# A change to a kernel

A Trainium2 kernel in raw Bass. Each change is traced through the code before it is run; then its result is given, and at the end why.

## The inputs

From the reference program:

~~~python
kernel_name = 'mk_hybrid_d1_jaxref_r8_85aea2'
~~~

The reference program's inputs, by name, type and shape:

~~~text
L0_attn_a_x: float32 [1, 2048, 256]
L0_attn_a_Wq: float32 [256, 256]
L0_attn_a_Wk: float32 [256, 256]
L0_attn_a_Wv: float32 [256, 256]
L0_attn_a_Wo: float32 [256, 256]
L0_attn_a_bo: float32 [256]
L0_attn_b_wq_w: float32 [256, 256]
L0_attn_b_wq_b: float32 [256]
L0_attn_b_wk_w: float32 [256, 256]
L0_attn_b_wk_b: float32 [256]
L0_attn_b_wkl_w: float32 [256, 64]
L0_attn_b_wkl_b: float32 [64]
L0_attn_b_wv_w: float32 [256, 256]
L0_attn_b_wv_b: float32 [256]
L0_attn_b_wvl_w: float32 [256, 64]
L0_attn_b_wvl_b: float32 [64]
L0_attn_b_upk_w: float32 [16, 64, 16]
L0_attn_b_upk_b: float32 [16, 16]
L0_attn_b_upv_w: float32 [16, 64, 16]
L0_attn_b_upv_b: float32 [16, 16]
L0_attn_b_wo_w: float32 [256, 256]
L0_attn_b_wo_b: float32 [256]
L0_ffn_gate_w: float32 [64, 256]
L0_ffn_gu_w: float32 [64, 128, 256]
L0_ffn_dp_w: float32 [64, 256, 64]
L0_ffn_sh_gate_w: float32 [64, 256]
L0_ffn_sh_up_w: float32 [64, 256]
L0_ffn_sh_down_w: float32 [256, 64]
L0_ffn_sh_gate1_w: float32 [1, 256]
~~~

## The kernel

This version passes the check below. Parts that the changes do not touch are left out, as marked.

~~~python
from contextlib import ExitStack
import numpy as np
import concourse.bass as bass
from concourse import mybir
F32 = mybir.dt.float32
F32R = mybir.dt.float32r
BF16 = mybir.dt.bfloat16
F16 = mybir.dt.float16
I32 = mybir.dt.int32
U32 = mybir.dt.uint32
ALU = mybir.AluOpType
ACT = mybir.ActivationFunctionType
AX = mybir.AxisListType
P = 128
S = 2048
E = 256
T = S // P
KC = E // P
QB = 512
NB = S // QB
TPB = QB // P
# ... lines 22 to 27 left out
Q_PLACES, K_PLACES = (slice(0, 2), slice(2, 3)), (slice(0, 3, 2), slice(1, 2))
TERMS = 3
HALF = P // 2
ROW_BIAS = TERMS * D
ROW_MAX = [ROW_BIAS + 2, ROW_BIAS]
# ... lines 33 to 42 stand in the diff
EI = 64
TOPK = 8
GC = NEXP + 2
# ... lines 46 to 55 left out
NRING, NOUT, NBUF, NFETCH = 5, 2, 2, 3
# ... lines 57 to 61 left out
EARLY = 4
# ... lines 63 to 68 left out
W_OFF, NWB = {}, 0
# ... lines 70 to 72 left out
NWA = W_OFF["kl"]
# ... lines 74 to 96 left out
def core_plan():
    SIGNAL, ROWS_BACK, LOAD, CYCLE = 45, 2600, 12000, 2.3
# ... lines 99 to 110 left out
    for g, b in BLOCKS:
        contexts.append(("ctx", g, b))
        if g == G - 1:
# ... lines 114 to 118 left out
    issue = pe = dve = act = pool = 0.0
    mode = None
    began, ended = [0.0, 0.0], [0.0, 0.0]
# ... lines 122 to 128 stand in the diff
        return QB - P * max(0, j - TPB * b)
    def ready(item):
        kind, g = item[0], item[1]
        bank = max_bank_free[uses % NMAX]
        if kind == "max":
            return max(bank, loaded[g]) if g in loaded else None
        if kind == "turn":
            return max(bank, reduced[item[1:]]) if item[1:] in reduced else None
# ... lines 137 to 148 left out
        if (item[4], 1) not in exps:
# ... lines 150 to 162 left out
    while any(at[k] < len(s) for k, s in enumerate(streams)):
        best = None
        for k, s in enumerate(streams):
            if at[k] < len(s):
                when = ready(s[at[k]])
                if when is not None:
                    same = mode == "halves" and s[at[k]][0] in ("max", "qk")
# ... lines 170 to 173 left out
        item = streams[k][at[k]]
# ... lines 175 to 177 left out
        mode = "halves" if kind in ("max", "qk") else kind
        if kind == "max":
            _, g, b, number = item
# ... lines 181 to 186 left out
            dve += 152 + QB / 0.96
            max_bank_free[uses % NMAX] = dve + 50
            uses += 1
            if number == len(bank_items(b)) - 1:
                dve += 300
                reduced[g, b] = dve + 50
        elif kind == "turn":
            issue = pe = whole(start + TURN)
            dve = max(dve, pe + SIGNAL) + 600
# ... lines 196 to 203 stand in the diff
            max_bank_free[uses % NMAX] = dve + 50
            uses += 1
            if g == G - 1:
                contexts_at["ctx", item[2]] = dve + 50
        elif kind == "turn_ctx":
# ... lines 209 to 211 left out
            max_bank_free[uses % NMAX] = dve + 50
# ... lines 213 to 221 left out
        elif kind == "qk":
            _, g, b, j, p, e = item
# ... lines 224 to 228 left out
            exp_bank_free[scored % 2] = act + 50
            scored += 1
            exps[e, p] = act + 50
# ... lines 232 to 239 stand in the diff
            pe = whole(start + 136 + 4 * n / CYCLE)
            issue = start + 500
            products[e] = pe + SIGNAL
            if j == TPB * (b + 1) - 1:
                act = max(act, pe + SIGNAL) + 600
                summed[g, b] = pv_bank_free = act + 50
                plan.append(("out", g, b))
# ... lines 247 to 251 left out
def expert_plan():
    LAND, STORED, LOADED, SIGNAL, BEHIND = 2.4, 3.2, 6.0, 0.15, 2.5
# ... lines 254 to 357 left out
        for k, (engine, items) in enumerate(streams):
# ... lines 359 to 367 left out
        engine, items = streams[k]
        item = items[at[k]]
# ... lines 370 to 375 left out
def build(nc, A, parts="afbf"):
# ... lines 377 to 379 left out
    with ctx:
        def sem(name):
            return ctx.enter_context(nc.semaphore(name))
        def tile(name, shape, dt=F32, stack=ctx):
            return stack.enter_context(nc.sbuf_tensor(f"{name}_t", shape, dt))
        exp_banks = [ctx.enter_context(nc.psum_tensor(f"exp_banks{i}", [P, 2, QB], F32)) for i in range(2)]
        late_banks = [ctx.enter_context(nc.psum_tensor(f"late_banks{i}", [P, 2, QB], F32)) for i in range(2)]
        max_banks = [late_banks[i // 2][:, i % 2, :] for i in range(NMAX)]
# ... lines 388 to 405 left out
        chunk_max = tile("chunk_max", [P, NB, GH, TPB, NCHUNK])
        attend = ExitStack()
# ... lines 408 to 456 stand in the diff
        neg_hi = tile("neg_hi", [GH * TPB, 2, P], F32R, core)
        neg_lo = tile("neg_lo", [GH * TPB, 2, P], F32R, core)
        sums = tile("sums", [P, 2, QB], F32, core)
        inv_den = tile("inv_den", [P, 2, TPB * GH], F32, core)
        core.close()
        attend.close()
        moe = ExitStack()
        weights = tile("weights", [P, NEXP * EW], F32, moe)
        temps = ExitStack()
# ... lines 466 to 489 left out
        places = tile("places", [P, 2], F32, temps)
        diagonal = tile("diagonal", [P, 2, P], F32, temps)
        earlier = tile("earlier", [NEXP, NEXP], F32, temps)
# ... lines 493 to 519 left out
        x_in = [sem(f"x_in{b}") for b in range(NB)]
# ... lines 521 to 535 left out
        xn_done = sem("xn_done")
        product = sem("product")
        hi_done = sem("hi_done")
# ... lines 539 to 546 stand in the diff
        chunks_set = sem("chunks_set")
        neg_high = sem("neg_high")
        neg_in = sem("neg_in")
        qk_product = sem("qk_product")
# ... lines 551 to 564 left out
        rows_out = sem("rows_out")
        routed = sem("routed")
# ... lines 567 to 613 left out
        def count_units(sem_of, count):
            for _ in range(count):
                freed_count[sem_of] += 1
                freed.append((sem_of, freed_count[sem_of]))
# ... lines 618 to 640 left out
        def wait_all_freed(engine, u):
            for of in (bank_free, bank_eased):
                if any(sem_of is of for sem_of, _ in freed[0:u]):
                    engine.wait_ge(of, max(count for sem_of, count in freed[0:u] if sem_of is of))
# ... lines 645 to 649 left out
        for layer in range(2):
# ... lines 651 to 655 left out
        for item in plan:
# ... lines 657 to 659 left out
        def sq_exp(layer, g, b, j, p):
            return layer * SQ + sq_of["qk", g, b, j, p, e_of[0, g, b, j]]
        mu_of = {}
        for item in plan:
            if item[0] in ("max", "turn", "ctx", "turn_ctx", "project"):
                mu_of[item] = len(mu_of)
        MU = len(mu_of)
# ... lines 667 to 670 left out
        FRESH_LOADS, LOADS = (4, 2), (6, 4)
# ... lines 672 to 683 left out
        def fetches_of(f, n):
            return f * (PAIRS + OTHER_FROM) + n + min(n, OTHER_FROM)
        def ring_uses(m):
# ... lines 687 to 694 stand in the diff
            uses = [32 * c for c in ([0] * max(NSTAGE) if layer == 0 else
                                     [len(range(i, NB * len(STAGED), NSTAGE[0])) for i in range(max(NSTAGE))])]
            for n in range(NB * len(STAGED)):
                place, name = n // len(STAGED), STAGED[n % len(STAGED)]
                stage = n % NSTAGE[layer]
                parts_of[layer, name, place] = stage, uses[stage]
                uses[stage] += 32
            if layer == 0:
                parts_out = [uses]
            else:
                parts_out.append(uses)
        def bias_col(name, m=0, rows=slice(0, P)):
            return bias_cols[rows, bias_of_col[name] + m:bias_of_col[name] + m + 1]
        def project_bias(layer, name):
            return None if layer == 0 else bias_col("q" if name[0] == "Q" else "upk", int(name[1]))
        block = ctx.enter_context(nc.Block())
        def experts_dma(sp, f, last, store):
            def load_weights(c):
                cols = slice(W_SPLITS[c] * EW, W_SPLITS[c + 1] * EW)
                sp.dma_start(weights[:, cols], A["experts"][:, cols]).then_inc(weights_in[c], 16)
            sp.dma_start(g_raw, A["router"]).then_inc(g_in, 16)
            sp.dma_start(sh_weights, A["experts"][:, NEXP * EW:(NEXP + 1) * EW]).then_inc(shared_in, 16)
            sp.wait_ge(max_free, (f + 1) * MU)
            load_weights(0)
            for i, b in enumerate(order_of["f", f]):
                sp.wait_ge(xn_done, T * norm_of["f", f] + (i + 1) * TPB)
                sp.dma_start(token_rows[f][b * QB:(b + 1) * QB, :].rearrange("(t p) e -> p t e", p=P),
# ... lines 722 to 730 stand in the diff
                if n == LAST_LOAD:
                    sp.wait_ge(weights_done, 2 * f + 1)
                    load_weights(EARLY + 2)
# ... lines 734 to 737 left out
            if last:
                for i, b in enumerate(MIDDLE):
# ... lines 740 to 742 left out
        def _(sp):
# ... lines 744 to 750 left out
            for b in range(NB):
                sp.dma_start(x[:, b * TPB:(b + 1) * TPB, :], block_of(A["x"], b)).then_inc(x_in[b], 16)
                if b == 0:
                    sp.dma_start(w_raw[:, 0:NWA], A["w_a"]).then_inc(w_in, 16)
# ... lines 755 to 763 left out
            for i, part in enumerate((slope_hi, slope_lo)):
                sp.dma_start(slope_parts[i, :, :].rearrange("h (k c) -> h k c", k=P // H),
                             part[:, :].bitcast(F32)).then_inc(const_out, 16)
            def attention(kind, layer):
# ... lines 768 to 770 left out
                    load_bias_rows(sp)
                    sp.dma_start(w_post_raw[:, :], A["w_b_post"]).then_inc(wpost_in, 16)
                def load_fresh(s):
# ... lines 774 to 783 stand in the diff
                        row = hh * HALF
                        for operand, rows in ((Qp[s], q_rows), (Kp[s], k_rows)):
                            of_half = rows[features, :, cols].rearrange("(p h d) r s -> h (d r) p s", p=2, h=2)[hh]
                            sp.dma_start(operand[row:row + ROW_BIAS, :, cols].bitcast(F32), of_half).then_inc(done, 16)
                        if layer == 0:
                            heads = slice(GH * g + 2 * hh, GH * g + 2 * hh + 2)
                            sp.dma_start(Kp[s][row + ROW_BIAS:row + ROW_BIAS + 2, :, cols].bitcast(F32),
# ... lines 791 to 797 stand in the diff
                        stage, _ = parts_of[layer, name, place]
# ... lines 799 to 805 stand in the diff
                            sp.dma_start(to, copies).then_inc(part_out[stage], 16)
# ... lines 807 to 832 stand in the diff
                else:
                    experts_dma(sp, n, (kind, n) == phases[-1], store)
            sp.wait_ge(x_out, 16 * NB)
        pool_norms = {3 * NG: (0, 1), 3 * NG + 38: (2,)}
        def inverse_std(pool, n, place):
            if n < len(phases):
                b = order_of[phases[n]][place]
                tiles = slice(b * TPB, (b + 1) * TPB)
                pool.wait_ge(aggr_done, n * T + (place + 1) * TPB)
                pool.tensor_scalar(var_eps[:, tiles], mean_var[:, tiles, 1], EPS, None, ALU.add).then_inc(eps_done, 1)
                pool.wait_ge(eps_done, n * NB + place + 1)
                pool.tensor_tensor(rstd[:, tiles], var_eps[:, tiles], minus_half[:, :].broadcast_to([P, TPB]), ALU.pow)\
                    .then_inc(rstd_done, 1)
        def experts_pool(pool, f):
            pool.wait_ge(max_free, (f + 1) * MU)
# ... lines 848 to 875 left out
            pool.wait_ge(rows_out, 16 * NB * (f + 1))
            pool.wait_ge(shared_gated, NSHARED * (f + 1))
            for m in range(GATHERS):
# ... lines 879 to 887 left out
                before = m - NRING
                if 0 <= before < 2 * NG:
                    pool.wait_ge(tile_turned, f * 2 * NG + before + 1)
                elif before >= 0:
                    pool.wait_ge(combined, f * 2 * NG + before - 2 * NG + 1)
# ... lines 893 to 904 left out
        def _(pool):
# ... lines 906 to 924 left out
            def attention(kind, layer):
# ... lines 926 to 946 left out
                pool.memset(values[:, :, :, D:2 * D], 0.0).then_inc(values_set, 1)
                pool.wait_ge(values_set, 2 * layer + 1)
                pool.memset(values[:, :, :, D:D + 1], 1.0).then_inc(values_set, 1)
                if layer == 0:
                    for a in range(2):
                        for to in range(2):
                            rows, of = slice(to * HALF, (to + 1) * HALF), slice(a * HALF, (a + 1) * HALF)
                            pool.wait_ge(ident_ready, 2 + 4 * a + 2 * to)
                            pool.tensor_copy(ident16[rows, a, :], ident[of, :]).then_inc(ident_ready, 1)
                            pool.wait_ge(ident_ready, 3 + 4 * a + 2 * to)
                            pool.tensor_copy(cut16[rows, a, :], cut[of, :]).then_inc(ident_ready, 1)
# ... lines 958 to 968 left out
                for item in plan:
                    if item[0] == "pv" and item[3] >= TPB * item[2]:
                        _, g, b, j, _ = item
                        e, off = e_of[layer, g, b, j], P * (j - TPB * b)
                        triangle = probs[:, e % NP, :, off:off + P]
                        pool.wait_ge(exp_done, sq_exp(layer, g, b, j, 1) + 1)
# ... lines 975 to 984 left out
        def experts_act(act, f):
            for i in range(KC * NB):
# ... lines 987 to 989 left out
                act.activation(plain_xT[:, k, b * QB:(b + 1) * QB], BANK[u % NBANK], ACT.Copy).then_inc(bank_eased, 1)
            act.wait_ge(logits_out, NB * (f + 1))
# ... lines 992 to 1004 left out
            for n in range(NSHARED):
# ... lines 1006 to 1009 left out
                for side in range(2):
                    rows = slice(side * EI, (side + 1) * EI)
                    act.activation(ring[rows, n % 2, :], BANK[n % 2][EI:P, 0:PW], ACT.Copy).then_inc(shared_up, 1)
# ... lines 1013 to 1021 left out
            for kind, n in scalar_plan:
                if kind == "fetch":
# ... lines 1024 to 1030 left out
                    if j % 2 == 0:
                        _, experts = nc.values_load_multi_w_load_instructions(
# ... lines 1033 to 1040 left out
                elif kind == "store":
# ... lines 1042 to 1048 left out
                    act.activation(tokensT[:, 0:KC * SLOTS].rearrange("p (k s) -> p k s", k=KC)[:, :, at * P:(at + 1) * P],
                                   turn_bank(n).rearrange("p (k c) -> p k c", k=KC),
                                   ACT.Copy).then_inc(tile_stored, 1)
# ... lines 1052 to 1056 left out
                elif kind == "out":
# ... lines 1058 to 1061 left out
                    act.activation(outs[:, out % NOUT, :, :].rearrange("p b (s c) -> p s b c", s=2),
                                   down_banks(n).rearrange("p s (b c) -> p s b c", b=2), ACT.Copy).then_inc(out_ready, 1)
        @block.scalar
        def _(act):
            def high_part(u, dst, bias=None, rows=slice(0, P)):
                act.wait_ge(product, u + 1)
                bank = BANK[u % NBANK][rows, :]
                if bias is None:
                    act.activation(dst, bank, ACT.Copy).then_inc(hi_done, 1)
                else:
                    act.activation(dst, bank, ACT.Identity, bias=bias).then_inc(hi_done, 1)
            def plain_part(u, dst, bias=None, rows=slice(0, P)):
                act.wait_ge(product, u + 1)
                bank = BANK[u % NBANK][rows, :]
                if bias is None:
                    act.activation(dst, bank, ACT.Copy).then_inc(bank_eased, 1)
                else:
                    act.activation(dst, bank, ACT.Identity, bias=bias).then_inc(bank_eased, 1)
            def attention(kind, layer):
# ... lines 1081 to 1083 left out
                for step, place in SEQUENCE[layer]:
                    if step == "turn":
# ... lines 1086 to 1091 left out
                        if layer == 0 and place == 0:
                            act.wait_ge(consts_in, 32)
                            act.activation(slope_hi[:, :], slope_raw[:, :], ACT.Copy).then_inc(slopes_ready, 1)
                        continue
                    for name, _ in PROJECT[layer]:
                        if name == "V":
                            continue
                        u = unit_of[layer, name, place]
                        if name in STAGED:
# ... lines 1101 to 1107 stand in the diff
                        else:
                            rows = LAT_OF[name]
# ... lines 1110 to 1115 stand in the diff
                        e = e_of[layer, g, b, j]
                        off = P * max(0, j - TPB * b)
                        sq = layer * SQ + sq_of[item]
                        act.wait_ge(qk_product, sq + 1)
                        if e >= NP:
                            act.wait_ge(pv_done, e - NP + 1)
                        act.activation(probs[:, e % NP, 2 * p:2 * p + 2, off:QB], exp_banks[sq % 2][:, :, off:QB],
                                       ACT.Exp, scale=D ** -0.5).then_inc(exp_done, 1)
                    elif item[0] == "out":
                        _, g, b = item
                        n = block_no(layer, g, b)
                        act.wait_ge(pv_done, e_of[layer, g, b, TPB * (b + 1) - 1] + 1)
                        if n % (G * NB) >= 2:
                            before = BLOCKS[BLOCKS.index((g, b)) - 2]
                            act.wait_ge(max_product, layer * MU + mu_of["ctx", before[0], before[1]] + 1)
                        act.activation(sums[:, n % 2, :], pv_banks[n % NPV][:, :], ACT.Copy).then_inc(sums_out, 1)
# ... lines 1132 to 1138 stand in the diff
                    attention(kind, n)
                else:
                    experts_act(act, n)
        def experts_pe(pe, f, turn, bank_of):
            phase = ("f", f)
            def router(i):
                b, bank = order_of[phase][i], BANK[i]
                wait_freed(pe, route_turn[f] + KC * (i + 1) - 1)
                for t in range(TPB):
                    for k in range(KC):
                        cols = slice((b * TPB + t) * P, (b * TPB + t + 1) * P)
                        last = pe.matmul(bank[:, t * GC:(t + 1) * GC], plain_xT[:, k, cols], g_raw[:, k * GC:(k + 1) * GC],
                                         start=k == 0, stop=k == KC - 1)
                last.then_inc(routed, 1)
# ... lines 1153 to 1160 left out
            def shared_gate_up(n):
                at = f * NSHARED + n
                if n == 0:
                    pe.wait_ge(shared_in, 16 * (f + 1))
                    pe.wait_ge(logits_out, NB * (f + 1))
# ... lines 1166 to 1243 left out
            for kind, n in tensor_plan:
# ... lines 1245 to 1259 left out
                elif kind == "gate_up":
# ... lines 1261 to 1271 left out
                    if j % 2 == 0:
                        _, starts = nc.values_load_multi_w_load_instructions(
# ... lines 1274 to 1304 left out
        def _(pe):
# ... lines 1306 to 1309 left out
            def three_passes(out, stationary, moving, chunks, start=True, stop=True):
                order = [(k, a, c) for k in range(chunks) for a, c in ((0, 0), (0, 1), (1, 0))]
# ... lines 1312 to 1326 left out
            def project_split(place):
# ... lines 1328 to 1330 left out
                for name, _ in PROJECT[0]:
# ... lines 1332 to 1334 left out
                    if name == "V":
                        for pair in range(2):
                            token_pair(bank_of(u + pair), pair, lambda a, k, t: xT[:, place % 2, a, k, t * P:(t + 1) * P],
                                       lambda c, k: weight((w_hi, w_lo)[c], w, k, slice(0, E)), KC).then_inc(product, 1)
# ... lines 1339 to 1376 left out
            def token_pair(bank, pair, stationary, moving, chunks):
                for t in range(2):
                    last = three_passes(bank[:, t * E:(t + 1) * E], lambda a, k: stationary(a, k, 2 * pair + t),
                                        moving, chunks)
                return last
            def max_bank(n):
                if n >= NMAX:
                    pe.wait_ge(max_free, n - NMAX + 1)
                return max_banks[n % NMAX]
            def attention(kind, layer):
# ... lines 1387 to 1394 left out
                        project_plain(place)
                wait_all_freed(pe, core_unit[layer])
# ... lines 1397 to 1415 stand in the diff
                        for p, r, c in parts:
                            begin, end = end, end + part_width(b, r, c)
                            t, rows = b * TPB + r, slice(hh * HALF, hh * HALF + (ROW_BIAS + 2 if layer == 0 else ROW_BIAS))
                            last = pe.matmul(bank[:, begin:end], Qp[s][rows, p, t * P:(t + 1) * P],
                                             Kp[s][rows, p, c * QB:c * QB + end - begin], start=True, stop=c < b)
                            if c == b:
                                rows = slice(hh * HALF, (hh + 1) * HALF)
# ... lines 1423 to 1426 left out
                    elif item[0] == "turn":
                        _, g, b = item
                        n = block_no(layer, g, b)
                        bank = max_bank(layer * MU + mu_of[item])
                        pe.wait_ge(neg_done, n + 1)
                        pe.transpose(bank[0:GH * TPB, 0:P], neg_max[:, n % 2, :, :].rearrange("p h t -> p (h t)"),
                                     ident[:, :]).then_inc(max_product, 1)
                    elif item[0] == "qk":
                        _, g, b, j, p, _ = item
# ... lines 1436 to 1447 left out
                        last.then_inc(qk_product, 1)
                    elif item[0] == "pv":
                        _, g, b, j, _ = item
# ... lines 1451 to 1455 left out
                        pe.wait_ge(exp_done, sq_exp(layer, g, b, j, 1) + 1)
# ... lines 1457 to 1463 left out
                    elif item[0] == "ctx":
                        _, g, b = item
# ... lines 1466 to 1471 left out
                    elif item[0] == "turn_ctx":
                        _, b, k = item
                        bank = max_bank(layer * MU + mu_of[item])
                        pe.wait_ge(max_free, layer * MU + mu_of["ctx", G - 1, b] + 1)
# ... lines 1476 to 1479 left out
                    elif item[0] == "project":
                        i = item[1]
# ... lines 1482 to 1488 stand in the diff
            for kind, n in phases:
                if kind != "f":
# ... lines 1491 to 1493 left out
        def experts_dve(dve, f, statistics, normalise, projection):
            phase = ("f", f)
            def logits_of(i):
                b = order_of[phase][i]
                dve.wait_ge(routed, NB * f + i + 1)
# ... lines 1499 to 1512 left out
            def exponents():
                dve.wait_ge(top_done, HT * (2 * f + 2))
                for h in range(2):
                    tiles = slice(HALVES[h].start, HALVES[h].stop)
                    dve.tensor_tensor(route[h][:, :, :], logits[:, tiles, 0:NEXP],
                                      top[:, tiles, 0:1].broadcast_to([P, HT, NEXP]), ALU.subtract).then_inc(soft_step, 1)
            def counted(h):
# ... lines 1520 to 1530 left out
                dve.tensor_tensor(spare[:, :], tally[:, :], block_rows[:, :], ALU.subtract).then_inc(count_step, 1)
# ... lines 1532 to 1571 left out
            def block_table(h, sums):
# ... lines 1573 to 1575 left out
                dve.tensor_reduce(places[:, 0:1], past[:, 0, :], AX.X, ALU.add).then_inc(place_step, 1)
                dve.tensor_tensor(past[:, 1, :], sums[:, NEXP:2 * NEXP], past[:, 0, :], ALU.mult).then_inc(place_step, 1)
                dve.wait_ge(place_step, step + 3)
                dve.tensor_reduce(places[:, 1:2], past[:, 1, :], AX.X, ALU.add).then_inc(place_step, 1)
# ... lines 1580 to 1584 left out
                for c in range(2):
                    dve.wait_ge(place_step, step + 5 + c)
                    dve.tensor_scalar(diagonal[:, c, :], ident[:, :], places[:, c:c + 1], None, ALU.mult).then_inc(place_step, 1)
# ... lines 1588 to 1620 left out
            dve.wait_ge(logits_out, NB * f + 2)
# ... lines 1622 to 1625 left out
            dve.wait_ge(logits_out, NB * (f + 1))
# ... lines 1627 to 1673 left out
            for kind, n in vector_plan:
# ... lines 1675 to 1692 left out
                elif kind == "other":
# ... lines 1694 to 1699 left out
                    if j % 2 == 0:
                        _, experts = nc.values_load_multi_w_load_instructions(
# ... lines 1702 to 1744 left out
        def _(dve):
# ... lines 1746 to 1754 left out
            def normalise(phase, b):
                n = norm_of.get(phase, -1) + 1
                if n < len(phases):
                    dve.wait_ge(rstd_done, n * NB + order_of[phases[n]].index(b) + 1)
                    xn = xn_route if phases[n][0] == "f" else xn_project
                    for t in range(b * TPB, (b + 1) * TPB):
                        dve.tensor_scalar(xn[:, t, :], x[:, t, :], mean_var[:, t, 0:1], rstd[:, t:t + 1],
                                          ALU.subtract, ALU.mult).then_inc(xn_done, 1)
            def low_part(u, hi_no, lo, hi, bias=None, rows=slice(0, P)):
                dve.wait_ge(hi_done, hi_no + 1)
                bank = BANK[u % NBANK][rows, :]
                if bias is None:
                    dve.tensor_tensor(lo, bank, hi.bitcast(F32), ALU.subtract).then_inc(bank_free, 1)
                else:
                    dve.scalar_tensor_tensor(out=lo, in0=bank, scalar=bias, in1=hi.bitcast(F32),
                                             op0=ALU.add, op1=ALU.subtract).then_inc(bank_free, 1)
            def project_steps(layer):
                for step, place in SEQUENCE[layer]:
                    if step == "turn":
                        u, n = unit_of[layer, "T", place], hi_of[layer, "T", place]
                        for k in range(KC if layer == 0 else 0):
                            low_part(u + k, n + k, xT[:, place % 2, 1, k, :], xT[:, place % 2, 0, k, :])
                            yield
                        continue
                    for name, _ in PROJECT[layer]:
# ... lines 1780 to 1786 stand in the diff
                            for pair in range(2):
                                dve.wait_ge(product, u + pair + 1)
                                for t in range(2):
                                    bank = BANK[(u + pair) % NBANK][:, t * E:(t + 1) * E].rearrange("p (h d) -> p h d", h=H)
                                    tile_no = order_of["ab"[layer], layer][place] * TPB + 2 * pair + t
                                    dst = values[:, tile_no, :, 0:D]
# ... lines 1793 to 1799 left out
            def attention(kind, layer, projection):
# ... lines 1801 to 1807 left out
                begun = set()
                for item in plan:
                    if item[0] == "max":
                        _, g, b, number = item
                        bn = block_no(layer, g, b)
                        mu = layer * MU + mu_of[item]
# ... lines 1814 to 1822 stand in the diff
                        if parts[0][1:] == parts[-1][1:]:
                            _, r, c = parts[0]
                            n = len(parts) * part_width(b, r, c)
                            p = slice(2 * parts[0][0] + hh, 2 * parts[-1][0] + hh + 1, 2)
# ... lines 1827 to 1833 left out
                        op.then_inc(max_free, 1)
                        if number == len(bank_items(b)) - 1:
                            dve.wait_ge(max_free, mu + 1)
# ... lines 1837 to 1841 left out
                            dve.tensor_reduce(neg_max[:, slot, :, :].rearrange("q h (u l) -> q h u l", l=2), rows,
                                              AX.X, ALU.max, negate=True).then_inc(neg_done, 1)
                    elif item[0] == "turn":
                        _, g, b = item
                        n = block_no(layer, g, b)
                        mu = layer * MU + mu_of[item]
                        bank = max_banks[mu % NMAX][0:GH * TPB, 0:P]
                        dve.wait_ge(max_product, mu + 1)
# ... lines 1850 to 1853 left out
                        dve.tensor_tensor(neg_lo[:, n % 2, :], bank, neg_hi[:, n % 2, :].bitcast(F32), ALU.subtract)\
                            .then_inc(max_free, 1)
                    elif item[0] == "ctx":
                        _, g, b = item
                        n = block_no(layer, g, b)
                        mu = layer * MU + mu_of[item]
                        dve.wait_ge(max_product, mu + 1)
                        if n >= 2:
                            dve.wait_ge(inv_done, n - 1)
                        bank = max_banks[mu % NMAX][:, :].rearrange("p (t r) -> p t r", r=2 * D)
# ... lines 1864 to 1867 left out
                        dve.tensor_tensor(out.rearrange("p t (h d) -> p t h d", h=GH),
                                          bank[:, :, 0:D].rearrange("p (t h) d -> p t h d", h=GH),
# ... lines 1870 to 1880 stand in the diff
                        dve.wait_ge(max_product, mu + 1)
                        dve.wait_ge(bias_added, layer + 1)
                        pair = x[:, 2 * i:2 * i + 2, :]
                        dve.tensor_tensor(pair, max_banks[mu % NMAX][:, :].rearrange("p (t e) -> p t e", t=2), pair, ALU.add)\
                            .then_inc(max_free, 1)
                        if i % 2:
                            dve.wait_ge(max_free, mu + 1)
                            statistics(phase, i // 2)
                            normalise(phase, i // 2)
            for b in range(NB):
# ... lines 1891 to 1948 left out
~~~

## The check

Each version is built for the chip and then run in the instruction-level simulator with its race detector on. The run must end, and the outputs must be finite and agree with the reference within bounds. A version can fail by a data race, a semaphore race, a deadlock, NaN or inf, wrong values, a read of memory that it has not written, or a refusal by the build. The simulator fills memory that was never written with NaN and refuses most reads of bytes that still belong to an earlier tile.

## Change 1, to the kernel above

~~~diff
--- before.py
+++ after.py
@@ -33,10 +33,14 @@
 GH = 4
 G = H // GH
 UP, DOWN = list(range(NB)), list(range(NB))[::-1]
-BLOCKS = [(g, b) for g in range(G) for b in (UP if g < G - 1 else DOWN)]
+BLOCKS = [(0, 0), (1, 0), (0, 1), (1, 1), (0, 2), (0, 3), (1, 2), (1, 3),
+          (2, 3), (2, 2), (3, 3), (3, 2), (2, 1), (3, 1), (2, 0), (3, 0)]
+LAST_OF = {g: [b for of, b in BLOCKS if of == g][-1] for g in range(G)}
+LATE_LOADS = ({2: (0, 3), 3: (1, 3)}, {})
+NEXT_LOADS = {6: 2, 8: 3}
 NP = 3
 FILL = 256
-NSTAGE, NSTAGE_HEAD = (8, 6), 4
+NSTAGE = (8, 6)
 NMAX, NPV = 3, 1
 NCHUNK = 6
 NEXP = 64
@@ -122,7 +126,7 @@
     max_bank_free = [0.0] * NMAX
     exp_bank_free = [0.0] * 2
     uses = scored = 0
-    reduced, turned, loaded, scored_group = {}, {}, {0: 0.0, 1: 0.0}, {}
+    reduced, turned, loaded = {}, {}, {0: 0.0, 1: 0.0}
     exps, products, summed, contexts_at = {}, {}, {}, {}
     pv_bank_free = 0.0
     def width(b, j):
@@ -196,8 +200,6 @@
             max_bank_free[uses % NMAX] = dve + 50
             uses += 1
             turned[item[1:]] = dve + ROWS_BACK
-            if item[2] == NB - 2 and 1 <= g < G - 1:
-                loaded[g + 1] = max(turned[item[1:]], scored_group.get(g - 1, dve)) + LOAD
         elif kind == "ctx":
             issue = pe = whole(start + CTX)
             dve = max(dve, pe + SIGNAL) + 720
@@ -232,8 +234,8 @@
             if p == 1 and j >= TPB * b:
                 pool = max(pool, act + 50) + 740
                 exps[e, p] = pool + 50
-            if p == 1 and j == T - 1:
-                scored_group[g] = pe
+            if p == 1 and g < 2 and (b, j) == (LAST_OF[g], T - 1):
+                loaded[g + 2] = pe + LOAD
         elif kind == "pv":
             _, g, b, j, e = item
             n = width(b, j)
@@ -408,49 +410,54 @@
         values = tile("values", [P, T, H, 2 * D], F32, attend)
         w_post = tile("w_post", [P, 2, KC, E], F32R, attend)
         bias_rows = tile("bias_rows", [P, 3, E], F32, attend)
-        plain = ExitStack()
-        tile("plain_head", [P, KC, S], F32, plain)
-        plain_xT = tile("plain_xT", [P, KC, S], F32, plain)
-        plain.close()
         routing = ExitStack()
-        tile("routing_head", [P, 2 * KC, S], F32, routing)
+        tile("routing_head", [P, KC, S], F32, routing)
         xn_route = tile("xn_route", [P, T, E], F32, routing)
+        plain_xT = tile("plain_xT", [P, KC, S], F32, routing)
         row_keys = [tile("row_keys0", [P, HT, NEXP], F32, routing)]
         route = [tile("route0", [P, HT, NEXP], F32, routing)]
         routing.close()
         pre = ExitStack()
+        tile("first_queries", [P, 2, S], F32R, pre)
         xn_project = tile("xn_project", [P, T, E], F32, pre)
+        tile("first_operands", [P, 2, 2, S], F32R, pre)
         whole = ExitStack()
         xT_whole = tile("xT_whole", [P, 2, KC, QB], F32, whole)
         whole.close()
         xT = tile("xT", [P, 2, 2, KC, QB], F32R, pre)
-        tile("operands", [P, 2 * KC, S], F32R, pre)
-        mid = tile("mid", [P, 2, KC, QB], F32, pre)
-        tile("mid_rest", [P, 2, KC, QB], F32, pre)
-        part_hi = [tile(f"part_hi{i}", [P, QB], F32R, pre) for i in range(NSTAGE_HEAD)]
-        part_lo = [tile(f"part_lo{i}", [P, QB], F32R, pre) for i in range(NSTAGE_HEAD)]
+        tile("first_keys", [P, 2, S], F32R, pre)
         w_raw = tile("w_raw", [P, NWB], F32, pre)
-        w_hi = tile("w_hi", [P, NWB], F32R, pre)
-        w_lo = tile("w_lo", [P, NWB], F32R, pre)
-        lat = tile("lat", [P, QB], F32, pre)
-        tile("lat_rest", [P, QB], F32, pre)
+        part_hi, part_lo = ([], []), ([], [])
+        def stages(layer, count, stack):
+            for _ in range(count):
+                i = len(part_hi[layer])
+                part_hi[layer].append(tile(f"part_hi{layer}{i}", [P, QB], F32R, stack))
+                part_lo[layer].append(tile(f"part_lo{layer}{i}", [P, QB], F32R, stack))
+        unsplit = ExitStack()
+        stages(1, NSTAGE[1] // 2, unsplit)
+        unsplit.close()
+        w_hi = tile("w_hi", [P, NWA], F32R, pre)
+        w_lo = tile("w_lo", [P, NWA], F32R, pre)
         w_post_raw = tile("w_post_raw", [P, KC * E], F32, pre)
+        second = ExitStack()
+        lat = tile("lat", [P, QB], F32, second)
+        mid = tile("mid", [P, 2, KC, QB], F32, second)
+        stages(1, NSTAGE[1] - NSTAGE[1] // 2, second)
+        second.close()
         cut = tile("cut", [P, P], F32, pre)
         slope_raw = tile("slope_raw", [P, S * H // P], F32, pre)
         slope_hi = tile("slope_hi", [P, S * H // P], F32R, pre)
         slope_lo = tile("slope_lo", [P, S * H // P], F32R, pre)
         fill = tile("fill", [S // FILL, FILL], F32R, pre)
-        for i in range(NSTAGE_HEAD, max(NSTAGE)):
-            part_hi.append(tile(f"part_hi{i}", [P, QB], F32R, pre))
-            part_lo.append(tile(f"part_lo{i}", [P, QB], F32R, pre))
+        stages(0, NSTAGE[0], pre)
         pre.close()
         core = ExitStack()
         Qp, Kp = [None, None], [None, None]
         Qp[1] = tile("Qp1", [P, 2, S], F32R, core)
         context = tile("context", [P, T, E], F32, core)
         Qp[0] = tile("Qp0", [P, 2, S], F32R, core)
-        contextT = tile("contextT", [P, 2, KC, S], F32R, core)
-        Kp[0] = contextT[:, 0, :, :]
+        Kp[0] = tile("Kp0", [P, 2, S], F32R, core)
+        contextT = tile("contextT", [P, 2, 2, KC, QB], F32R, core)
         Kp[1] = tile("Kp1", [P, 2, S], F32R, core)
         probs = tile("probs", [P, NP, GH, QB], F32, core)
         neg_max = tile("neg_max", [P, 2, GH, TPB], F32, core)
@@ -539,8 +546,9 @@
         bank_free = sem("bank_free")
         bank_eased = sem("bank_eased")
         part_out = [sem(f"part_out{i}") for i in range(max(NSTAGE))]
+        fresh_in = [sem(f"fresh_in{i}") for i in range(2)]
         ops_in = [sem(f"ops_in{i}") for i in range(2)]
-        first_in = [sem(f"first_in{b}") for b in range(NB)]
+        first_in = [[sem(f"first_in{g}{b}") for b in range(NB)] for g in range(2)]
         max_product = sem("max_product")
         max_free = sem("max_free")
         neg_done = sem("neg_done")
@@ -687,8 +695,6 @@
             return m // NRING
         def ring_base(f, slot):
             return f * len(range(slot, GATHERS, NRING))
-        def turned(t, part, order=UP):
-            return lambda i: t[:, part, i % KC, order[i // KC] * QB:(order[i // KC] + 1) * QB]
         LAT_OF = {"VL": slice(0, DL), "KL": slice(DL, 2 * DL)}
         parts_of = {}
         for layer in range(2):
@@ -722,9 +728,10 @@
                              xn_route[:, b * TPB:(b + 1) * TPB, :]).then_inc(rows_out, 16)
             for c in range(1, EARLY):
                 load_weights(c)
+            sp.wait_ge(rows_out, 16 * NB * (f + 1))
+            sp.wait_ge(routed, NB * (f + 1))
+            load_weights(EARLY)
             sp.wait_ge(shared_product, NSHARED * (f + 1))
-            load_weights(EARLY)
-            sp.wait_ge(rows_out, 16 * NB * (f + 1))
             load_weights(EARLY + 1)
             for n in range(PAIRS):
                 h, j = half_of(n)
@@ -774,10 +781,10 @@
                     ones_in = one_rows.rearrange("r (o s) -> r o s", o=1).broadcast_to([2, 2, S])
                     for row in (0, HALF):
                         sp.dma_start(Kp[s][row + ROW_MAX[layer]:row + ROW_MAX[layer] + 2, :, :].bitcast(F32), ones_in)\
-                            .then_inc(ops_in[s], 16)
+                            .then_inc(fresh_in[s], 16)
                         if layer == 0:
                             sp.dma_start(Qp[s][row + ROW_BIAS:row + ROW_BIAS + 2, :, :].bitcast(F32), ones_in)\
-                                .then_inc(ops_in[s], 16)
+                                .then_inc(fresh_in[s], 16)
                 def load_group(g, cols, done):
                     s, features = g % 2, slice(GH * D * g, GH * D * (g + 1))
                     for hh in range(2):
@@ -791,7 +798,10 @@
                                          slope_parts[:, heads, cols]).then_inc(done, 16)
                 if layer == 0:
                     sp.wait_ge(const_out, 16 * (2 + 2))
+                def load_block(g, b):
+                    load_group(g, slice(b * QB, (b + 1) * QB), first_in[g][b])
                 load_fresh(0)
+                load_fresh(1)
                 for place in range(NB):
                     b = order_of[kind, layer][place]
                     for name in [name for name, _ in PROJECT[layer] if name in STAGED]:
@@ -799,7 +809,7 @@
                         wait_freed(sp, unit_of[layer, name, place])
                         dst, places = (q_rows, Q_PLACES) if name[0] == "Q" else (k_rows, K_PLACES)
                         m = int(name[1])
-                        for part, place_of in zip((part_hi, part_lo), places):
+                        for part, place_of in zip((part_hi[layer], part_lo[layer]), places):
                             to = dst[m * P:(m + 1) * P, place_of, b * QB:(b + 1) * QB]
                             copies = part[stage][:, :].bitcast(F32).rearrange("p (r s) -> p r s", r=1)\
                                 .broadcast_to([P, to.shape[1], QB])
@@ -807,26 +817,29 @@
                     for name in ("Q0", "K0"):
                         stage, before = parts_of[layer, name, place]
                         sp.wait_ge(part_out[stage], before + 32)
-                    load_group(0, slice(b * QB, (b + 1) * QB), first_in[b])
+                    for g in range(2):
+                        if (g, b) not in LATE_LOADS[layer].values():
+                            load_block(g, b)
                 sp.wait_ge(product, core_unit[layer])
                 wait_all_freed(sp, core_unit[layer])
-                for g, b in BLOCKS:
+                for i, (g, b) in enumerate(BLOCKS):
                     n = block_no(layer, g, b)
                     s = g % 2
+                    if i in LATE_LOADS[layer]:
+                        load_block(*LATE_LOADS[layer][i])
                     sp.wait_ge(max_free, layer * MU + mu_of["turn", g, b] + 1)
                     for p in range(2):
                         for r, rows in ((ROW_MAX[layer], neg_hi), (ROW_MAX[layer] + 1, neg_lo)):
                             sp.dma_start(Qp[s][r:r + HALF + 1:HALF, p, b * QB:(b + 1) * QB].bitcast(F32),
                                          rows[8 * p:8 * p + 8, n % 2, :].bitcast(F32)).then_inc(neg_in, 16)
                     sp.wait_ge(neg_in, 64 * (n + 1))
-                    if (g, b) == (0, 1):
-                        for stage in range(NSTAGE[layer]):
-                            sp.wait_ge(part_out[stage], parts_out[layer][stage])
-                        load_fresh(1)
-                        load_group(1, slice(0, S), ops_in[1])
-                    if b == NB - 2 and 1 <= g < G - 1:
-                        sp.wait_ge(qk_product, sq_exp(layer, g - 1, NB - 1, T - 1, 1) + 1)
-                        load_group(g + 1, slice(0, S), ops_in[s ^ 1])
+                    if i in NEXT_LOADS:
+                        of = NEXT_LOADS[i]
+                        if of == 2:
+                            for stage in range(NSTAGE[layer]):
+                                sp.wait_ge(part_out[stage], parts_out[layer][stage])
+                        sp.wait_ge(qk_product, sq_exp(layer, of - 2, LAST_OF[of - 2], T - 1, 1) + 1)
+                        load_group(of, slice(0, S), ops_in[of % 2])
             for kind, n in phases:
                 if kind != "f":
                     attention(kind, n)
@@ -1101,7 +1114,7 @@
                             stage, before = parts_of[layer, name, place]
                             if before:
                                 act.wait_ge(part_out[stage], before)
-                            high_part(u, part_hi[stage][:, :], project_bias(layer, name))
+                            high_part(u, part_hi[layer][stage][:, :], project_bias(layer, name))
                         elif name in ("VM", "KM"):
                             for m in range(2):
                                 plain_part(u + m, mid[:, "KV".index(name[0]), m, :], bias_col(name[0].lower(), m))
@@ -1110,6 +1123,8 @@
                             plain_part(u, lat[rows, :], bias_col(name[0].lower() + "l", 0, rows), rows)
                 act.wait_ge(product, core_unit[layer])
                 wait_all_freed(act, core_unit[layer])
+                for stage in range(NSTAGE[layer]):
+                    act.wait_ge(part_out[stage], parts_out[layer][stage])
                 for item in plan:
                     if item[0] == "qk":
                         _, g, b, j, p, _ = item
@@ -1132,7 +1147,7 @@
                     elif item[0] == "turn_ctx":
                         mu = layer * MU + mu_of[item]
                         act.wait_ge(max_product, mu + 1)
-                        act.activation(turned(contextT, 0)(item[1] * KC + item[2]), max_banks[mu % NMAX][:, :], ACT.Copy)\
+                        act.activation(contextT[:, item[1] % 2, 0, item[2], :], max_banks[mu % NMAX][:, :], ACT.Copy)\
                             .then_inc(ctx_high, 1)
             for kind, n in phases:
                 if kind != "f":
@@ -1397,19 +1412,19 @@
                 pe.wait_ge(ident_ready, 10)
                 pe.wait_ge(values_set, 2 * layer + 2)
                 begun = set()
-                def before(s):
-                    return sum(FRESH_LOADS[i] + (s + 1) * LOADS[i] for i in range(layer))
                 for item in plan:
                     if item[0] == "max":
                         _, g, b, number = item
                         s = g % 2
                         if g not in begun:
                             begun.add(g)
-                            count = FRESH_LOADS[layer] + LOADS[layer] * (g // 2 + s)
-                            pe.wait_ge(ops_in[s], 16 * (before(s) + count))
-                        if g == 0 and (g, b) not in begun:
+                            if g < 2:
+                                pe.wait_ge(fresh_in[s], 16 * sum(FRESH_LOADS[0:layer + 1]))
+                            else:
+                                pe.wait_ge(ops_in[s], 16 * sum(LOADS[0:layer + 1]))
+                        if g < 2 and (g, b) not in begun:
                             begun.add((g, b))
-                            pe.wait_ge(first_in[b], 16 * sum(LOADS[0:layer + 1]))
+                            pe.wait_ge(first_in[g][b], 16 * sum(LOADS[0:layer + 1]))
                         hh, parts = bank_items(b)[number]
                         bank = max_bank(layer * MU + mu_of[item])
                         end = 0
@@ -1482,7 +1497,7 @@
                         bank = max_bank(layer * MU + mu_of[item])
                         pe.wait_ge(max_free, layer * MU + mu_of["turn_ctx", 2 * i // TPB, KC - 1] + 1)
                         pe.wait_ge(wpost_split, 2 * (layer + 1))
-                        token_pair(bank, i, lambda a, k, t: contextT[:, a, k, t * P:(t + 1) * P],
+                        token_pair(bank, i, lambda a, k, t: contextT[:, t // TPB % 2, a, k, t % TPB * P:(t % TPB + 1) * P],
                                    lambda c, k: w_post[:, c, k, :], KC).then_inc(max_product, 1)
                 pe.wait_ge(max_free, (layer + 1) * MU)
             pe.wait_ge(ident_ready, 1)
@@ -1780,7 +1795,7 @@
                         u, n = unit_of[layer, name, place], hi_of[layer, name, place]
                         if name in STAGED:
                             stage, _ = parts_of[layer, name, place]
-                            low_part(u, n, part_lo[stage][:, :], part_hi[stage][:, :], project_bias(layer, name))
+                            low_part(u, n, part_lo[layer][stage][:, :], part_hi[layer][stage][:, :], project_bias(layer, name))
                             yield
                         elif name == "V":
                             dve.wait_ge(bias_in, 16 * (layer + 1))
@@ -1814,9 +1829,9 @@
                         slot = bn % 2
                         if bn not in begun:
                             begun.add(bn)
-                            if bn >= NB:
-                                before = max(n for n in range(bn) if BLOCKS[n % len(BLOCKS)][1] == b)
-                                dve.wait_ge(neg_done, before + 1)
+                            same = [n for n in range(bn) if BLOCKS[n % len(BLOCKS)][1] == b]
+                            if same:
+                                dve.wait_ge(neg_done, same[-1] + 1)
                         bank = max_banks[mu % NMAX]
                         hh, parts = bank_items(b)[number]
                         dve.wait_ge(max_product, mu + 1)
@@ -1870,11 +1885,10 @@
                                           inv.broadcast_to([P, TPB, GH, D]), ALU.mult).then_inc(max_free, 1)
                     elif item[0] == "turn_ctx":
                         _, b, k = item
-                        i = b * KC + k
                         mu = layer * MU + mu_of[item]
                         dve.wait_ge(ctx_high, layer * KC * NB + DOWN.index(b) * KC + k + 1)
-                        dve.tensor_tensor(turned(contextT, 1)(i), max_banks[mu % NMAX][:, :],
-                                          turned(contextT, 0)(i).bitcast(F32), ALU.subtract).then_inc(max_free, 1)
+                        dve.tensor_tensor(contextT[:, b % 2, 1, k, :], max_banks[mu % NMAX][:, :],
+                                          contextT[:, b % 2, 0, k, :].bitcast(F32), ALU.subtract).then_inc(max_free, 1)
                     elif item[0] == "project":
                         i = item[1]
                         mu = layer * MU + mu_of[item]
~~~

### Trace

1. Hunks in order.
   - Constants: interleaved `BLOCKS`, `LAST_OF`, `LATE_LOADS`, `NEXT_LOADS`, and `NSTAGE` without a head count.
   - Planner: `loaded[g + 2]` is set at the last qk of group g.
   - SBUF layout: routing, `pre` and `core` rearranged; `w_hi`/`w_lo` cut to NWA; layer-1 stages aliased; `contextT` halved into two block slots.
   - Semaphores: `fresh_in`, and `first_in[g][b]`.
   - Helper `turned` removed.
   - Expert weight chunk 4 gated on `rows_out` and `routed`.
   - SP: `load_fresh(1)` early, `load_block`, late and next loads.
   - ACT: `part_out` waits before the plan, and the new `contextT` index.
   - PE: new operand waits and `contextT` index.
   - DVE: `part_lo[layer]`, the `same` wait, and `contextT`.

2. Dimensions. G is 4 and GH is 4, so H=16. The view `"p (t r) -> p t r", r=2 * D` of 512 columns, matched to TPB*GH=16 entries, gives D=16. Also S=2048, E=256, T=16, KC=2, QB=512.

3. Layout relative to the start of `pre`, in KiB.
   - `pre`: `first_queries` 0-16, `xn_project` 16-32, `first_operands` 32-64, `xT` 64-80, `first_keys` 80-96.
   - `core`: `Qp1` 0-16, `context` 16-32, `Qp0` 32-48, `Kp0` 48-64, `contextT` 64-80, `Kp1` 80-96.
   - The early loads of both groups fall only on reserved places, so they do not touch `xn_project` or `xT` within a layer.

4. Does `probs` (from 96) overwrite data still in use? It lies over `w_raw` and possibly layer-1 stages. ACT now waits `part_out[stage]` at `parts_out[layer][stage]`. Layer 0 has 16 staged items over 8 stages, 2*32=64 each. Layer 1 starts at 64. The counts agree.

5. Routing. `xn_route` now lies at 16-32, tile for tile over `context`. DVE writes block b after `max_product` of project b, and PE read `context` block b in an earlier turn_ctx. That is ordered. `plain_xT` at 32-48 lies over `Qp0`, which is dead after the last qk.
   Weight chunk 4 formerly needed only `shared_product`, so it may reach old `plain_xT` (16-32), where `xn_route` lies now. The new waits `rows_out` and `routed` cover its DMA and PE readers. Chunk 5 still follows `shared_product`. This closes.

6. Semaphore counts. Fresh loads: layer 0 issues 2*(1+1)=4, layer 1 issues 2, as `FRESH_LOADS` says. A group load has 3 DMAs per half in layer 0 (6) and 2 in layer 1 (4), as `LOADS` says. `ops_in[0]` serves only group 2 and `ops_in[1]` only group 3, so `16 * sum(LOADS[0:layer+1])` is the full count each time.

7. Deadlock around the late loads? At i=2 SP loads (0,3), needed by block 5. SP needs turns 0 and 1 first. Two `neg_max` slots suggest turn n-2 precedes the end of max n, though that wait is left out. At i=3 it loads (1,3), for block 7.
   At i=6 SP waits for the last qk of (0,3), block 5, whose neg rows have already been sent. The planner opens group 2 only after that qk. At i=8 the wait is for block 7's last qk, again already supplied. `neg_hi` slots for turns 7 and 9 depend on neg rows 5 and 7, also sent. No cycle is found.

8. `contextT[:, b % 2]`: block 1 reuses block 3's slot. If the contexts stream keeps project 6,7 before turn_ctx of block 1, ACT's wait on `max_product` covers the reads. The stream's middle lines are left out. The order of `(3, b)` is 3,2,1,0, matching `DOWN.index(b)`. DVE's `same` wait for block 1 is `neg_done` 1, from block 0, issued earlier.

9. Space. `unsplit` and `second` are closed and add nothing by themselves, but `stages(0, NSTAGE[0], pre)` now comes after a full 96 KiB head. Formerly 4 of the 8 stages lay inside that head. Growth of `pre` in bytes is +16384 (stages) -4096 (`lat` and `lat_rest`) -8*(NWB-NWA). It can be material, so the sum is needed.

10. Known concurrent tiles during `pre`, in bytes per partition:
    - `x` (16*256 fp32, live in every phase) 16384
    - `chunk_max` 4*4*4*6*4 = 1536
    - `values` 16*16*32*4 = 32768
    - `w_post` 4096, `bias_rows` 3072
    - `pre` head 98304
    - `w_post_raw` 2048, `cut` 512, three slope tiles 3072, `fill` 1024
    - eight layer-0 stages 8*4096 = 32768

    Sum: 16384+1536+32768+4096+3072 = 57856; +98304 = 156160; +2048+512+3072+1024 = 162816; +32768 = 195584. To this come 4*NWB for `w_raw` and 8*NWA for `w_hi` and `w_lo`.

11. How large is NWA? The `W_OFF` loop behind its definition is left out. Layer 0 projects Q0,Q1, K0,K1 and V, each a 256x256 weight, which is KC*E=512 columns. `w_raw[:, 0:NWA]` is filled from `w_a`, so NWA is about 1536, and NWB exceeds it by the `kl` and later matrices.
    With NWB equal to NWA the three tiles take 12*1536 = 18432 bytes. The total is 214016. SBUF per the Trainium skill (SBUF page) has 224 KiB per partition less 16 KiB of descriptor scratch, about 208 KiB = 212992. The sum is already 1024 bytes over, without `ident`, `ident16`, `mean_var`, or the layer-1 columns of `w_raw` (512 more columns add 2048 bytes).

12. Does the same sum contradict the version before? There: 57856 + 98304 + 6656 (small tiles) + 4096 (lat) + 16384 (four late stages) = 183296, plus 12*NWB. With NWB=2048 that is 207872, under 212992 with 5120 left for the small constants. The sum agrees with a passing build before, and the change adds 16384-4096-4096 = 8192, giving 216064. This does not close.

13. Remaining place: `load_fresh(1)` and the layer-1 stages at new addresses over expert tiles such as `tokensT`. Those tiles and the gating waits are left out, so a race there can be neither shown nor excluded.

14. Weighing. Loads, counts, waits and aliasing within a layer hold as printed. The space sum exceeds the partition by a few KiB under the natural reading of NWA, and it would be met first, when `stages(0, NSTAGE[0], pre)` allocates its last tiles. The uncertainty is the unseen NWA, NWB and exact limit. The forecast is a refusal by the build for lack of SBUF space.

Verdict before the run: the build refuses it (chance of passing: 30 in 100).

### Result

The version passed the check. It also gave the right result on a Trainium2 chip.

## Why change 1 passed

A near version failed with a data race:

~~~text
RaceCondition: Single-core race (core 0)
WRITE(weights_t) without proper synchronization with prior op READ(xn_route_t) which is PE instruction #2905, but this WRITE is only synchronized with PE instructions through #2864. The current op is SDMA packets on HWDGE queue of SP (qSPDynamicHW) engines 0,1,2,3,4,5,6,7,8,9,10,11,12,13,14,15 (#187 on engine 0).
Prior Instruction I-15439 :  PE Matmult wait:S[bank_free]>=31 out=[dt.float32@late_banks1_set:[[1024, 128], [1, 128]]] in=[dt.float32@ident_t_set:[[128, 128], [1, 128]], dt.float32@xn_route_t_set:[[4096, 128], [1, 128]]] start_tensor_calc=True stop_tensor_calc=True is_transpose=True tile_size=(128, 128) tile_position=(0, 0) 
[cut]
~~~

From that version to this one:

~~~diff
--- before.py
+++ after.py
@@ -730,4 +730,5 @@
                 load_weights(c)
             sp.wait_ge(rows_out, 16 * NB * (f + 1))
+            sp.wait_ge(routed, NB * (f + 1))
             load_weights(EARLY)
             sp.wait_ge(shared_product, NSHARED * (f + 1))
@@ -1829,7 +1830,7 @@
                         if bn not in begun:
                             begun.add(bn)
-                            earlier = [n for n in range(bn) if BLOCKS[n % len(BLOCKS)][1] == b]
-                            if earlier:
-                                dve.wait_ge(neg_done, earlier[-1] + 1)
+                            same = [n for n in range(bn) if BLOCKS[n % len(BLOCKS)][1] == b]
+                            if same:
+                                dve.wait_ge(neg_done, same[-1] + 1)
                         bank = max_banks[mu % NMAX]
                         hh, parts = bank_items(b)[number]
~~~

The easiest place to break was the early load of weight chunk 4. `weights` reuses attention memory, and the new layout puts `xn_route` in the old place of `plain_xT`. `xn_route` has two kinds of reader: the row-store DMAs, which `sp.wait_ge(rows_out, 16 * NB * (f + 1))` covers, and PE transposes, which it does not.

The near version had only that wait before `load_weights(EARLY)`. Its message names the WRITE of `weights_t` against PE #2905, a transpose reading `xn_route_t`, with the write ordered only through PE #2864. The passing version adds `sp.wait_ge(routed, NB * (f + 1))`.

`routed` is raised by each router's last matmul. Each router first runs `wait_freed(pe, route_turn[f] + KC * (i + 1) - 1)`, so it follows the draining of that block's transposed banks. The fourth increment, i=3, covers all KC*NB = 8 units. The TensorE page also says that matmuls complete in program order.

The deciding rule, taken from the message and the code, is that a DMA overwriting reused bytes must be ordered after every reader of them, on each engine. In the kernel before the change, `load_weights(EARLY)` stood behind `shared_product`, whose producer waits for `logits_out`; likely that covered the transposes. The chip ran the passing version correctly; the near version on a chip is not run.

The trace in hindsight. Steps 11 and 12 went wrong. Step 11 says "NWA is about 1536", read off weight names, and step 12 takes "NWB=2048". Neither value is printed, yet a refusal by about 1 to 3 KiB was forecast from them. What the code does give is step 9's difference: 12288 - 8*(NWB-NWA) bytes for `pre`. That is zero or negative once NWB-NWA reaches 1536, so the printed lines did not establish even growth.

Step 12's agreement with the earlier build tested only the guess for NWB, and could not confirm the new total. The sum also took 208 KiB as the builder's exact limit. The build accepted the layout, so at least one of these assumptions is false; the run does not say which.

Step 5 reached the right wait and closed it correctly, but named neither the transposes nor how `routed` follows them.

To carry over. When a layout change moves a buffer under a tile that DMA refills early, list every engine that reads the old buffer and match each to a wait before the load. Do not forecast a space refusal from guessed tile widths when the printed difference can have either sign.
